# Ordering of the prologue's query and max-score steps, the attention-to-MoE hand-over on every engine, and the weight and routing-weight transposes

A Trainium2 kernel in raw Bass, reviewed for correctness before it was run.

## The reference

~~~python
import numpy as np
import jax
import jax.numpy as jnp
def _softmax(x, axis=-1):
    return jax.nn.softmax(x, axis=axis)
def _gelu(x):
    return jax.nn.gelu(x, approximate=True)
def _silu(x):
    return jax.nn.silu(x)
def _sigmoid(x):
    return jax.nn.sigmoid(x)
def _layernorm(x, axis=-1, eps=1e-05):
    m = jnp.mean(x, axis=axis, keepdims=True)
    v = jnp.var(x, axis=axis, keepdims=True)
    return (x - m) / jnp.sqrt(v + eps)
def _scatter_add(tgt, idx, src, axis=0):
    return tgt.at[idx].add(src)
def _segment_sum(src, seg, n):
    return jax.ops.segment_sum(src, seg, n)
kernel_name = 'mk_xattn_ffn_d1_seqx_r8_5ba744'
def setup_inputs(seed: int=0):
    np.random.seed(seed)
    _w = jnp.asarray
    def _rec_inputs():
        import jax
        import jax.numpy as jnp
        _rk = jax.random.key(seed)
        x = -7.109e-05 + 0.9999 * jax.random.normal(jax.random.fold_in(_rk, 1), (16, 256, 128), jnp.float32)
        _lenS = 256 - jax.random.randint(jax.random.fold_in(_rk, 7), (16,), 0, max(1, 256 // 4) + 1, jnp.int32)
        _lenS2 = 1601 - jax.random.randint(jax.random.fold_in(_rk, 8), (16,), 0, max(1, 1601 // 4) + 1, jnp.int32)
        _ctx_768P = jax.random.normal(jax.random.fold_in(_rk, 11), (16, 16, 96), jnp.float32)
        _ctx_768c = jax.random.dirichlet(jax.random.fold_in(_rk, 511), 0.3 * jnp.ones((16,), jnp.float32), (16, 1601))
        _ctx_768t = jnp.einsum('bsk,bkd->bsd', _ctx_768c, _ctx_768P)
        _ctx_768t = _ctx_768t * jax.lax.rsqrt(jnp.mean(jnp.square(_ctx_768t)) + 1e-12) * 0.953939
        ctx_768 = 0.000486113 + 1.00014 * (_ctx_768t + 0.3 * jax.random.normal(jax.random.fold_in(_rk, 611), (16, 1601, 96), jnp.float32))
        return (x, ctx_768)
    x, ctx_768 = _rec_inputs()
    def _L0_xattn_setup():
        import jax, jax.numpy as jnp
        import numpy as np
        HEADS = 16
        DIM_HEAD = 64
        SCALE = DIM_HEAD ** (-0.5)
        key = jax.random.key(seed)
        ks = jax.random.split(key, 7)
        B, Nq, Dq = (16, 512, 128)
        Nc, Dc = (77, 96)
        inner = HEADS * DIM_HEAD
        return {'x': jax.random.normal(ks[0], (B, Nq, Dq), jnp.float32), 'context': jax.random.normal(ks[1], (B, Nc, Dc), jnp.float32), 'Wq': jax.random.normal(ks[2], (Dq, inner), jnp.float32) * Dq ** (-0.5), 'Wk': jax.random.normal(ks[3], (Dc, inner), jnp.float32) * Dc ** (-0.5), 'Wv': jax.random.normal(ks[4], (Dc, inner), jnp.float32) * Dc ** (-0.5), 'Wo': jax.random.normal(ks[5], (inner, Dq), jnp.float32) * inner ** (-0.5), 'bo': jnp.zeros((Dq,), jnp.float32)}
    _L0_xattn_all = _L0_xattn_setup()
    _L0_xattn_in = {k: v for k, v in _L0_xattn_all.items() if k in ('Wq', 'Wk', 'Wv', 'Wo', 'bo')}
    del _L0_xattn_all
    def _L0_ffn_setup():
        import jax, jax.numpy as jnp
        import numpy as np
        from jax import lax
        B, S, H = (2, 128, 128)
        I = 64
        E = 32
        TOP_K = 4
        N_GROUP = 4
        TOPK_GROUP = 2
        SCALE = 2.5
        N_SHARED = 2
        SH_I = I * N_SHARED
        def _route(tokens, router_weight, router_bias):
            logits = tokens.astype(jnp.float32) @ router_weight.astype(jnp.float32).T
            scores = jax.nn.sigmoid(logits)
            sfc = scores + router_bias[None, :]
            T = tokens.shape[0]
            grp = sfc.reshape(T, N_GROUP, E // N_GROUP)
            group_scores = lax.top_k(grp, 2)[0].sum(-1)
            _, gidx = lax.top_k(group_scores, TOPK_GROUP)
            gmask = jax.nn.one_hot(gidx, N_GROUP, dtype=sfc.dtype).sum(1)
            smask = jnp.broadcast_to(gmask[:, :, None], (T, N_GROUP, E // N_GROUP)).reshape(T, E)
            tmp = jnp.where(smask > 0, sfc, 0.0)
            _, topk_idx = lax.top_k(tmp, TOP_K)
            topk_w = jnp.take_along_axis(scores, topk_idx, axis=1)
            topk_w = topk_w / (topk_w.sum(-1, keepdims=True) + 1e-20)
            topk_w = topk_w * SCALE
            return (topk_idx, topk_w)
        key = jax.random.key(seed)
        ks = jax.random.split(key, 10)
        std = 0.02
        return {'hidden_states': jax.random.normal(ks[0], (B, S, H), jnp.float32), 'router_weight': jax.random.normal(ks[1], (E, H), jnp.float32) * std, 'router_bias': jnp.zeros((E,), jnp.float32), 'gate_w': jax.random.normal(ks[2], (E, I, H), jnp.float32) * std, 'up_w': jax.random.normal(ks[3], (E, I, H), jnp.float32) * std, 'down_w': jax.random.normal(ks[4], (E, H, I), jnp.float32) * std, 'shared_gate_w': jax.random.normal(ks[5], (SH_I, H), jnp.float32) * std, 'shared_up_w': jax.random.normal(ks[6], (SH_I, H), jnp.float32) * std, 'shared_down_w': jax.random.normal(ks[7], (H, SH_I), jnp.float32) * std}
    _L0_ffn_all = _L0_ffn_setup()
    _L0_ffn_in = {k: v for k, v in _L0_ffn_all.items() if k in ('router_weight', 'router_bias', 'gate_w', 'up_w', 'down_w', 'shared_gate_w', 'shared_up_w', 'shared_down_w')}
    del _L0_ffn_all
    return {'x': x, 'ctx_768': ctx_768, 'L0_xattn_Wq': _L0_xattn_in['Wq'], 'L0_xattn_Wk': _L0_xattn_in['Wk'], 'L0_xattn_Wv': _L0_xattn_in['Wv'], 'L0_xattn_Wo': _L0_xattn_in['Wo'], 'L0_xattn_bo': _L0_xattn_in['bo'], 'L0_ffn_router_weight': _L0_ffn_in['router_weight'], 'L0_ffn_router_bias': _L0_ffn_in['router_bias'], 'L0_ffn_gate_w': _L0_ffn_in['gate_w'], 'L0_ffn_up_w': _L0_ffn_in['up_w'], 'L0_ffn_down_w': _L0_ffn_in['down_w'], 'L0_ffn_shared_gate_w': _L0_ffn_in['shared_gate_w'], 'L0_ffn_shared_up_w': _L0_ffn_in['shared_up_w'], 'L0_ffn_shared_down_w': _L0_ffn_in['shared_down_w']}
def reference(x, ctx_768, L0_xattn_Wq, L0_xattn_Wk, L0_xattn_Wv, L0_xattn_Wo, L0_xattn_bo, L0_ffn_router_weight, L0_ffn_router_bias, L0_ffn_gate_w, L0_ffn_up_w, L0_ffn_down_w, L0_ffn_shared_gate_w, L0_ffn_shared_up_w, L0_ffn_shared_down_w):
    import jax
    import jax.numpy as jnp
    def _L0_xattn_ref(x, context, Wq, Wk, Wv, Wo, bo):
        import jax, jax.numpy as jnp
        import numpy as np
        HEADS = 16
        DIM_HEAD = 64
        SCALE = DIM_HEAD ** (-0.5)
        B, Nq, _ = x.shape
        Nc = context.shape[1]
        q = (x @ Wq).reshape(B, Nq, HEADS, DIM_HEAD).transpose(0, 2, 1, 3)
        k = (context @ Wk).reshape(B, Nc, HEADS, DIM_HEAD).transpose(0, 2, 1, 3)
        v = (context @ Wv).reshape(B, Nc, HEADS, DIM_HEAD).transpose(0, 2, 1, 3)
        sim = jnp.einsum('bhid,bhjd->bhij', q, k) * SCALE
        attn = jax.nn.softmax(sim, axis=-1)
        out = jnp.einsum('bhij,bhjd->bhid', attn, v)
        out = out.transpose(0, 2, 1, 3).reshape(B, Nq, HEADS * DIM_HEAD)
        return out @ Wo + bo
    def _L0_ffn_ref(hidden_states, router_weight, router_bias, gate_w, up_w, down_w, shared_gate_w, shared_up_w, shared_down_w):
        import jax, jax.numpy as jnp
        import numpy as np
        from jax import lax
        B, S, H = (2, 128, 128)
        I = 64
        E = 32
        TOP_K = 4
        N_GROUP = 4
        TOPK_GROUP = 2
        SCALE = 2.5
        N_SHARED = 2
        SH_I = I * N_SHARED
        def _route(tokens, router_weight, router_bias):
            logits = tokens.astype(jnp.float32) @ router_weight.astype(jnp.float32).T
            scores = jax.nn.sigmoid(logits)
            sfc = scores + router_bias[None, :]
            T = tokens.shape[0]
            grp = sfc.reshape(T, N_GROUP, E // N_GROUP)
            group_scores = lax.top_k(grp, 2)[0].sum(-1)
            _, gidx = lax.top_k(group_scores, TOPK_GROUP)
            gmask = jax.nn.one_hot(gidx, N_GROUP, dtype=sfc.dtype).sum(1)
            smask = jnp.broadcast_to(gmask[:, :, None], (T, N_GROUP, E // N_GROUP)).reshape(T, E)
            tmp = jnp.where(smask > 0, sfc, 0.0)
            _, topk_idx = lax.top_k(tmp, TOP_K)
            topk_w = jnp.take_along_axis(scores, topk_idx, axis=1)
            topk_w = topk_w / (topk_w.sum(-1, keepdims=True) + 1e-20)
            topk_w = topk_w * SCALE
            return (topk_idx, topk_w)
        tokens = hidden_states.reshape(-1, H)
        topk_idx, topk_w = _route(tokens, router_weight, router_bias)
        gate_vals = jax.nn.silu(jnp.einsum('th,eih->tei', tokens, gate_w))
        up_vals = jnp.einsum('th,eih->tei', tokens, up_w)
        hidden_vals = gate_vals * up_vals
        expert_out = jnp.einsum('tei,ehi->teh', hidden_vals, down_w)
        sel = jnp.take_along_axis(expert_out, topk_idx[:, :, None], axis=1)
        mixed = (sel * topk_w[:, :, None].astype(sel.dtype)).sum(1)
        mixed = mixed.reshape(hidden_states.shape)
        sg = jax.nn.silu(jnp.einsum('bsh,ih->bsi', hidden_states, shared_gate_w))
        su = jnp.einsum('bsh,ih->bsi', hidden_states, shared_up_w)
        shared = jnp.einsum('bsi,hi->bsh', sg * su, shared_down_w)
        return mixed + shared
    x = x + _L0_xattn_ref(_layernorm(x, axis=-1), ctx_768, L0_xattn_Wq, L0_xattn_Wk, L0_xattn_Wv, L0_xattn_Wo, L0_xattn_bo)
    x = x + _L0_ffn_ref(_layernorm(x, axis=-1), L0_ffn_router_weight, L0_ffn_router_bias, L0_ffn_gate_w, L0_ffn_up_w, L0_ffn_down_w, L0_ffn_shared_gate_w, L0_ffn_shared_up_w, L0_ffn_shared_down_w)
    return x
_drawn_inputs = setup_inputs
def setup_inputs(seed=0):
    import zlib
    import numpy as np
    out = dict(_drawn_inputs(seed))
    spreads = {'L0_xattn_bo': (0.0, 0.1), 'L0_ffn_router_bias': (0.0, 0.8)}
    factors = {'L0_ffn_router_weight': 8.0,
     'L0_ffn_gate_w': 8.0,
     'L0_ffn_up_w': 8.0,
     'L0_ffn_down_w': 8.0,
     'L0_ffn_shared_gate_w': 8.0,
     'L0_ffn_shared_up_w': 8.0,
     'L0_ffn_shared_down_w': 8.0}
    for name, (base, spread) in spreads.items():
        noise = np.random.default_rng([zlib.crc32(name.encode()), seed]).standard_normal(out[name].shape)
        drawn = base * np.exp(spread * noise) if base else spread * noise
        out[name] = jnp.asarray(drawn.astype(out[name].dtype))
    for name, factor in factors.items():
        out[name] = (out[name] * factor).astype(out[name].dtype)
    return out
~~~

## The kernel before

This version failed with a data race:

~~~text
PsumBankConflict: PSUM bank conflict (core 0): PE WRITE(side) and the earlier DVE READ(side) both use PSUM bank 6, partitions 0-31, and nothing orders them: the earlier instruction is DVE instruction #145 and engine PE is only synchronized with DVE instructions through #144. Two engines may not access one 2048-byte PSUM bank within the same 32-partition quadrant at the same time, reads included and whether or not their bytes overlap (here partitions 0-95 on DVE and 0-127 on PE): the bank is one single-ported RAM per partition and the hardware does not arbitrate. On trn2 the NEFF runs to completion and NRT reports TRAINIUM_NC_ERROR_TYPE_PSUM_COLLISION (NRT_EXEC_COMPLETED_WITH_ERR, code 1004), a colliding read can return corrupted data and a colliding Activation or DVE write is mostly dropped; measured for every pairing of a PE write, an Activation read or write and a DVE read or write in one block, clean across quadrants and across banks. Order the two with a semaphore wait, or put them on different banks. (neuron-cc's scheduler fences such pairs, in a pass concourse does not run; Tile serializes the accesses to each PSUM bank.)
Prior Instruction I-2748 : DVE TensorTensor wait:S[queries_hi_kept]>=2 out=[dt.float32r@qT_lo_set:[[2048, 96], [1, 1024]]] in=[dt.float32@side_set:[[1024, 96], [1, 1024]], dt.float32@qT_max_set:[[1024, 96], [1, 1024]]] op=AluOpType.subtract  update:S[queries_lo_kept]++1
[cut]
~~~

Parts that the change does not touch are left out, as marked.

~~~python
from contextlib import ExitStack
import concourse.bass as bass
from concourse import mybir
ALU = mybir.AluOpType
ACT = mybir.ActivationFunctionType
AX = mybir.AxisListType
F32 = mybir.dt.float32
F32R = mybir.dt.float32r
I32 = mybir.dt.int32
P = 128
BANK = 512
TOP_K, N_EGROUP, TOPK_EGROUP, ROUTE_SCALE = 4, 4, 2, 2.5
EPS = 1e-5
BIG = 1e30
def xattn_moe(nc, x, ctx, Wq, Wk, Wv, Wo, bo, router_w, router_b, gate_w, up_w, down_w,
              sh_gate_w, sh_up_w, sh_down_w, out):
    B, NQ, D = x.shape
    _, NC, DC = ctx.shape
    INNER = Wq.shape[1]
    DH = 64
    H = INNER // DH
    E, EI, _ = gate_w.shape
    SCALE = float(DH) ** -0.5
    assert D == P and NQ == 2 * P and H == 16 and EI * 2 == P and sh_gate_w.shape[0] == P
    GH = 4
    GQ = GH * NQ
    NGB = H // GH
    NG = B * NGB
    FULL = NC // P
    TAIL = NC - FULL * P
    S = FULL + 1
    QT = 4
    SPAD = NGB * QT
    MAXW = 402
    NKPAD = 4 * MAXW
    DOUBLES = NKPAD - NC
    NM = 2 * (GQ // P)
    T = B * NQ // P
    NCH = T // 4
    NP = E // 2 + 1
    YW = D + 1
    OW = DC + 1
    stack = ExitStack()
    with stack:
        def sb(where, name, shape, dt=F32):
            return where.enter_context(nc.sbuf_tensor(name, shape, dt))
        def sem(name):
            return stack.enter_context(nc.semaphore(name))
# ... lines 49 to 77 left out
        with ExitStack() as early:
# ... lines 79 to 82 left out
            WT = sb(early, "WT", [P, 3, P])
# ... lines 84 to 90 left out
        x2T_f = sb(moe, "x2T_f", [P, 2, BANK])
        w_nat = sb(moe, "w_nat", [P, 3, NP, P])
        gu_hi = sb(moe, "gu_hi", [P, 2, NP, P], F32R)
        gu_lo = sb(moe, "gu_lo", [P, 2, NP, P], F32R)
        dT = sb(moe, "dT", [P, NP, P])
        rw_nat = sb(moe, "rw_nat", [E, D])
        rwT = sb(moe, "rwT", [P, E])
# ... lines 98 to 118 left out
        st = stack.enter_context(nc.psum_tensor("st", [P, 2, 2, BANK], F32))
        op = stack.enter_context(nc.psum_tensor("op", [P, 2, BANK], F32))
        side = stack.enter_context(nc.psum_tensor("side", [P, 2, BANK], F32))
        s_x = sem("x_landed")
        s_w = sem("attn_weights_landed")
        s_nat = [sem("context_landed_even"), sem("context_landed_odd")]
        s_id = sem("identity_ready")
        s_set = sem("buffers_preset")
# ... lines 127 to 136 left out
        s_abk = sem("weight_products_kept")
        s_As = sem("A_staged")
        s_cs = sem("context_staged")
        s_cf = sem("context_turned")
        s_ch = sem("context_hi_kept")
        s_cd = sem("context_lo_kept")
        s_v = sem("values_split")
        s_qf = sem("queries_projected")
        s_qh = sem("queries_hi_kept")
        s_qd = sem("queries_lo_kept")
        s_mf = sem("max_scores_made")
        s_md = sem("max_scores_reduced")
        s_mc = sem("maxima_combined")
        s_tf = sem("maxima_turned")
        s_td = sem("maxima_kept")
        s_ml = sem("maxima_row_landed")
        s_qk = sem("scores_made")
        s_ex = sem("probabilities_made")
# ... lines 155 to 157 left out
        s_yf = sem("head_outputs_projected")
        s_yd = sem("head_outputs_added")
        s_mw = sem("moe_weights_landed")
        s_mp = sem("moe_constants_ready")
        s_kt = sem("moe_weights_turned")
        s_kh = sem("moe_weights_hi_kept")
        s_kd = sem("moe_weights_kept")
        s_lg = sem("router_logits_made")
        s_ls = sem("router_exponentials_kept")
# ... lines 167 to 172 left out
        s_wf = sem("routing_weights_turned")
        s_wk = sem("turned_routing_weights_kept")
        s_ga = sem("gate_made")
        s_up = sem("up_and_weights_made")
        s_si = sem("gate_activated")
        s_hd = sem("hidden_made")
        s_dn = sem("hidden_projected")
        s_fin = sem("chunk_finished")
        s_out = sem("chunk_stored")
        x_tok = x.rearrange("b (q p) d -> p (b q) d", p=P)
        out_tok = out.rearrange("b (q p) d -> p (b q) d", p=P)
        both = lambda t: t.rearrange("p a b -> p (a b)")
        a_ps, b_ps = (side[:, 1, :], op[:, 1, :]), (op[:, 0, :], st[:, 0, 1, :])
        def rows(s):
            return P if s < FULL else TAIL
        def groups(eng, body, before=None):
            with eng.Fori(0, B // 2) as bb:
                for par in range(2):
                    if before:
                        before(eng.snap(bb * 2 + par), bb, par)
                    with eng.Fori(0, NGB) as i:
                        body(eng.snap(bb * (2 * NGB) + (par * NGB) + i), bb * 2 + par, i, par)
        block = stack.enter_context(nc.Block())
        @block.sync
        def _(sp):
            sp.dma_start(x1[:, 2:T + 2, :], x_tok).then_inc(s_x, 16)
            def load_context(batch, par):
                src = ctx[batch, 0:FULL * P, :].rearrange("(p t) d -> p t d", t=FULL)
                sp.dma_start(nat[:, par, 0:FULL, :], src).then_inc(s_nat[par], 16)
                sp.dma_start(nat[0:TAIL, par, FULL, :], ctx[batch, FULL * P:NC, :]).then_inc(s_nat[par], 16)
                sp.dma_start(nat[TAIL:TAIL + DOUBLES, par, FULL, :],
                             ctx[batch, 0:DOUBLES, :]).then_inc(s_nat[par], 16)
            sp.wait_ge(s_set, 1)
            load_context(0, 0)
            sp.dma_start(Wq_sb[:, :], Wq).then_inc(s_w, 16)
            sp.dma_start(Wk_sb[:, :], Wk).then_inc(s_w, 16)
            sp.dma_start(Wv_sb[:, :], Wv).then_inc(s_w, 16)
            sp.dma_start(Wo_sb[:, :, :], Wo.rearrange("(c p) n -> p c n", p=P)).then_inc(s_w, 16)
            sp.dma_start(bo_rows[:, :], bo.rearrange("(a d) -> a d", a=1).to_broadcast([P, D])).then_inc(s_w, 16)
            load_context(1, 1)
            def send_max_row(count, slot):
                sp.wait_ge(s_td, count + 1)
                sp.dma_start(qT_hi[DC:OW, slot, :].bitcast(F32).rearrange("o (a b) -> o a b", b=P),
                             m_row[:, :].bitcast(F32)).then_inc(s_ml, 16)
            send_max_row(0, 0)
            def before(b, bb, par):
                sp.wait_ge(s_v, b * NGB + NGB)
                sp.wait_ge(s_cs, b * NGB + NGB)
                load_context((bb * 2 + (par + 2)) % B, par)
            def body(G, b, i, par):
                send_max_row(G + 1, (i + 1) % 2)
            groups(sp, body, before)
            sp.wait_ge(s_yd, 2 * NG + 2)
            for k, (w, shared) in enumerate(((gate_w, sh_gate_w), (up_w, sh_up_w))):
                for two in range(2):
                    src = w.rearrange("(c t) i h -> t i c h", t=2)[two]
                    sp.dma_start(w_nat[two * EI:(two + 1) * EI, k, 0:NP - 1, :], src).then_inc(s_mw, 16)
                sp.dma_start(w_nat[:, k, NP - 1, :], shared).then_inc(s_mw, 16)
            sp.dma_start(w_nat[:, 2, 0:NP - 1, :].rearrange("p c (t i) -> p (c t) i", t=2),
                         down_w.rearrange("e h i -> h e i")).then_inc(s_mw, 16)
            sp.dma_start(w_nat[:, 2, NP - 1, :], sh_down_w).then_inc(s_mw, 16)
            sp.dma_start(rw_nat[:, :], router_w).then_inc(s_mw, 16)
            sp.dma_start(rb_rows[:, :], router_b.rearrange("(a e) -> a e", a=1).to_broadcast([P, E])).then_inc(s_mw, 16)
            with sp.Fori(0, NCH) as c:
                sp.wait_ge(s_fin, c + 1)
                sp.dma_start(out_tok[:, bass.ds(c * 4, 4), :], x1[:, bass.ds(c * 4 + 2, 4), :]).then_inc(s_out, 16)
            sp.wait_ge(s_out, 16 * NCH)
        @block.gpsimd
        def _(pool):
            steps = [0]
            def link(ins):
                steps[0] += 1
                ins.then_inc(s_plink, 1)
                pool.wait_ge(s_plink, steps[0])
            link(pool.memset(ident[:, :], 0.0))
            pool.affine_select(out=ident[:, :], in_=ident[:, :], compare_op=ALU.not_equal, fill=1.0,
                               base=0, pattern=[[-1, P]], channel_multiplier=1).then_inc(s_id, 1)
            pool.wait_ge(s_id, 1)
            def stage_A(count, g):
                pool.wait_ge(s_qf, count)
                pool.tensor_copy(A_stage[:, :, :], A_all[:, bass.ds(g * GH, GH), :]).then_inc(s_As, 1)
            def quarter(count, i, par):
                tiles = bass.ds(i * QT, QT)
                pool.wait_ge(s_cf, count)
                pool.tensor_copy(c_stage[:, :, :], nat[:, par, tiles, :]).then_inc(s_cs, 1)
            def split_values(count, i, par):
                tiles = bass.ds(i * QT, QT)
                pool.tensor_copy(v_hi[:, par, tiles, 0:DC], nat[:, par, tiles, :]).then_inc(s_vh, 1)
                pool.wait_ge(s_vh, count + 1)
                pool.tensor_tensor(v_lo[:, par, tiles, 0:DC], nat[:, par, tiles, :],
                                   v_hi[:, par, tiles, 0:DC].bitcast(F32), ALU.subtract).then_inc(s_v, 1)
            pool.wait_ge(s_nat[0], 48)
            with pool.Fori(0, NGB) as i:
                quarter(i, i, 0)
                split_values(i, i, 0)
            pool.wait_ge(s_abk, H // 2)
            stage_A(0, 0)
            def body(G, b, i, par):
                stage_A(G + 1, (i + 1) % NGB)
                pool.wait_ge(s_nat[1 - par], (b // 2) * 48 + 48 * (par + 1))
                quarter(G + NGB, i, 1 - par)
                pool.wait_ge(s_pv, G * S)
                split_values(G + NGB, i, 1 - par)
            groups(pool, body)
            pool.wait_ge(s_yd, 2 * NG + 2)
            link(pool.memset(sel_plain[:, :, :], 0.0))
            pick = sel_plain[:, :, :].rearrange("p c (t i) -> p c t i", t=2)
            for base in (0, -E):
                link(pool.affine_select(out=pick, in_=pick, compare_op=ALU.not_equal, fill=1.0, base=base,
                                        pattern=[[-2, E // 2], [-1, 2], [0, EI]], channel_multiplier=1))
            pool.tensor_copy(sel[:, :, :], sel_plain[:, :, :]).then_inc(s_mp, 1)
            link(pool.iota(turn_i[:, :], pattern=[[-1, E]], base=E, channel_multiplier=0))
            pool.tensor_copy(turn[:, :], turn_i[:, :]).then_inc(s_mp, 1)
            pool.memset(w_cat[:, :, 2 * E:P], 0.0).then_inc(s_mp, 1)
        @block.tensor
        def _(pe):
            pe.wait_ge(s_id, 1)
            def turn_tokens(count, keep_psum=st):
                for u in range(2):
                    k = count + u
                    pe.wait_ge(s_xn, k + 1)
                    if u == 0:
                        pe.wait_ge(s_xT, count)
                    for t in range(4):
                        mm = pe.transpose(st[:, u, 0, t * P:(t + 1) * P], xn[:, u, t, :], ident[:, :])
# ... lines 298 to 321 left out
            def project_queries(g, batch):
                pe.wait_ge(s_As, g + 1)
                for h in range(GH):
                    mm = pe.matmul(side[0:DC, h // 2, (h % 2) * NQ:(h % 2 + 1) * NQ], A_stage[:, h, :],
                                   xnT[:, bass.ds(batch * NQ, NQ)], start=True, stop=True)
                mm.then_inc(s_qf, 1)
            def max_scores(g, k, par):
                pe.wait_ge(s_md, g * NM + k)
                if k == 0:
                    pe.wait_ge(s_qh, g * 2 + 2)
                for j in range(2):
                    mm = pe.matmul(side[:, j, 0:MAXW], qT_max[:, (k // 2) * P:(k // 2 + 1) * P],
                                   cT_hi[0:DC, par, ((k % 2) * 2 + j) * MAXW:((k % 2) * 2 + j + 1) * MAXW],
                                   start=True, stop=True)
                mm.then_inc(s_mf, 1)
            def turn_maxima(g):
                pe.wait_ge(s_mc, g + 1)
                pe.transpose(side[0:NM // 2, 0, 0:P], m_neg[:, :], ident[:, :]).then_inc(s_tf, 1)
            with pe.Fori(0, NGB) as i:
                pe.wait_ge(s_cd, i)
                turn_context(i)
            pe.wait_ge(s_cd, NGB)
            pe.wait_ge(s_set, 11)
            pe.wait_ge(s_xT, NCH)
            project_queries(0, 0)
            for k in range(NM):
                max_scores(0, k, 0)
            turn_maxima(0)
            def scores(G, s, i, par):
                m = rows(s)
                keys = slice(s * P, s * P + m)
                for j in range(2):
                    cols = slice(j * BANK, (j + 1) * BANK)
                    o = st[0:m, s % 2, j, :]
                    pe.matmul(o, cT_hi[:, par, keys], qT_hi[:, i % 2, cols], start=True, stop=False)
                    pe.matmul(o, cT_hi[0:DC, par, keys], qT_lo[:, i % 2, cols], start=False, stop=False)
                    mm = pe.matmul(o, cT_lo[:, par, keys], qT_hi[0:DC, i % 2, cols], start=False, stop=True)
                mm.then_inc(s_qk, 1)
            def weigh(s, par):
                m = rows(s)
                for j in range(2):
                    cols = slice(j * BANK, (j + 1) * BANK)
                    o = op[0:OW, j, :]
                    pe.matmul(o, v_hi[0:m, par, s, :], p_hi[0:m, s % 4, cols], start=(s == 0), stop=False)
                    pe.matmul(o, v_hi[0:m, par, s, :], p_lo[0:m, s % 4, cols], start=False, stop=False)
                    mm = pe.matmul(o, v_lo[0:m, par, s, :], p_hi[0:m, s % 4, cols], start=False,
# ... lines 368 to 376 left out
            def body(G, b, i, par):
                n = pe.snap(G * S)
                def qk(s):
                    if s == 0:
                        pe.wait_ge(s_qd, G + 1)
                        pe.wait_ge(s_ml, G * 16 + 16)
                        pe.wait_ge(s_ex, n)
                    elif s >= 2:
                        pe.wait_ge(s_ex, n + (s - 1))
                    scores(G, s, i, par)
                def pv(s):
                    if s == 0:
                        pe.wait_ge(s_v, b * NGB + NGB)
                        pe.wait_ge(s_oe, G)
                    pe.wait_ge(s_lo, n + (s + 1))
                    weigh(s, par)
                qk(0)
                pe.wait_ge(s_td, G + 1)
                turn_context(G + NGB)
                qk(1)
                pe.wait_ge(s_cd, G + (NGB + 1))
                project_queries(G + 1, bb_next(b, i))
                qk(2)
                pv(0)
                qk(3)
                pe.wait_ge(s_qd, G + 2)
                pe.wait_ge(s_oe, G)
                project_heads(G * 2, 0, (i + (NGB - 1)) % NGB)
                pv(1)
                pe.wait_ge(s_yd, G * 2 + 1)
                project_heads(G * 2 + 1, 1, (i + (NGB - 1)) % NGB)
                k = 0
                next_par = (par + (i + 1) // NGB) % 2
                for s in range(4, S):
                    qk(s)
                    if k < NM:
                        if k == 0:
                            pe.wait_ge(s_yd, G * 2 + 2)
                        max_scores(G + 1, k, next_par)
                        k += 1
                    pv(s - 2)
                    if k < NM:
                        max_scores(G + 1, k, next_par)
                        k += 1
                turn_maxima(G + 1)
                pv(S - 2)
                pv(S - 1)
            def bb_next(b, i):
                return b + (i + 1) // NGB
            groups(pe, body)
            pe.wait_ge(s_td, NG + 1)
            pe.wait_ge(s_oe, NG)
            project_heads(2 * NG, 0, NGB - 1)
            pe.wait_ge(s_yd, 2 * NG + 1)
            project_heads(2 * NG + 1, 1, NGB - 1)
            pe.wait_ge(s_yd, 2 * NG + 2)
            pe.wait_ge(s_mw, 160)
            turns = [(k, c) for k in range(3) for c in range(NP)]
            pe.transpose(side[:, 0, 0:E], rw_nat[:, :], ident[0:E, 0:E]).then_inc(s_kt, 1)
            for n0 in range(0, len(turns), 4):
                j = n0 // 4
                pe.wait_ge(s_kd, max(j - 1, 0) + 1)
                for t, (k, c) in enumerate(turns[n0:n0 + 4]):
                    mm = pe.transpose(op[:, j % 2, t * P:(t + 1) * P], w_nat[:, k, c, :], ident[:, :])
                mm.then_inc(s_kt, 1)
            with pe.Fori(0, NCH // 2) as k:
                turn_tokens(k * 2 + NCH)
                for u in range(2):
                    pe.wait_ge(s_x2f, (k * 2 + (u + 1)) * 2)
                    pe.wait_ge(s_ls, k * 2 + u)
                    for t in range(4):
                        mm = pe.matmul(side[:, 0, t * E:(t + 1) * E], x2T_f[:, u, t * P:(t + 1) * P],
                                       rwT[:, :], start=True, stop=True)
                    mm.then_inc(s_lg, 1)
            for c in range(NCH):
                pe.wait_ge(s_rt, c + 1)
                for t in range(4):
                    mm = pe.transpose(side[:, 1, t * P:(t + 1) * P], w_cat[:, t, :], ident[:, :])
                mm.then_inc(s_wf, 1)
            pe.wait_ge(s_wk, NCH)
            gate_ps, up_ps, rep_ps = st[:, 0], st[:, 1], side
            with pe.Fori(0, NCH) as c:
                n = pe.snap(c * NP)
                chunk = bass.ds(c * BANK, BANK)
                def three(o, k, p):
                    pe.matmul(o, gu_hi[:, k, p, :], x2T_hi[:, chunk], start=True, stop=False)
                    pe.matmul(o, gu_hi[:, k, p, :], x2T_lo[:, chunk], start=False, stop=False)
                    return pe.matmul(o, gu_lo[:, k, p, :], x2T_hi[:, chunk], start=False, stop=True)
                def down(p):
                    pe.wait_ge(s_hd, n + (p + 1))
                    if p == 0:
                        pe.wait_ge(s_fin, c)
                    for t in range(4):
                        mm = pe.matmul(op[:, 0, t * P:(t + 1) * P], hid[:, p % 3, t * P:(t + 1) * P],
                                       dT[:, p, :], start=(p == 0 and t == 0), stop=(p == NP - 1),
                                       skip_group_check=True)
                    mm.then_inc(s_dn, 1)
                for p in range(NP):
                    if p != 1:
                        pe.wait_ge(s_si, n + max(p - 1, 0))
                    three(gate_ps[:, p % 2, :], 0, p).then_inc(s_ga, 1)
                    if p != 1:
                        pe.wait_ge(s_hd, n + max(p - 1, 0))
                    mm = three(up_ps[:, p % 2, :], 1, p)
                    if p < NP - 1:
                        mm = pe.matmul(rep_ps[:, p % 2, :], sel[:, p, :], wT[:, chunk], start=True, stop=True)
                    mm.then_inc(s_up, 1)
                    if p >= 1:
                        down(p - 1)
                down(NP - 1)
        @block.scalar
        def _(act):
# ... lines 489 to 503 left out
            act.wait_ge(s_set, 11)
            with act.Fori(0, NGB) as i:
                context_hi(i, i, 0)
            queries_hi(0, 0)
            def body(G, b, i, par):
                n = act.snap(G * S)
                def exp(s):
                    m = rows(s)
                    act.wait_ge(s_qk, n + (s + 1))
                    if s >= 2:
                        act.wait_ge(s_lo, n + (s - 1))
                    act.activation(p_full[0:m, s % 2, :], both(st[0:m, s % 2]), ACT.Exp, scale=SCALE)
                    if s >= 4:
                        act.wait_ge(s_pv, n + (s - 3))
                    act.activation(p_hi[0:m, s % 4, :], both(st[0:m, s % 2]), ACT.Exp,
                                   scale=SCALE).then_inc(s_ex, 1)
                exp(0)
                context_hi(G + NGB, i, 1 - par)
                exp(1)
                queries_hi(G + 1, (i + 1) % 2)
                for s in range(2, S):
                    exp(s)
                act.wait_ge(s_pv, n + S)
                act.activation(oT[:, :], both(op[0:OW]), ACT.Copy).then_inc(s_oe, 1)
            groups(act, body)
            act.wait_ge(s_yd, 2 * NG + 2)
            act.wait_ge(s_var, 2)
            act.activation(std[:, :], var[:, :], ACT.Sqrt).then_inc(s_std, 1)
            for j in range((3 * NP + 3) // 4):
                act.wait_ge(s_kt, j + 2)
                lo, hi = 4 * j, min(4 * j + 4, 3 * NP)
                cut = min(max(2 * NP, lo), hi)
                gu = gu_hi[:, :, :, :].rearrange("p a b c -> p (a b) c")
                src = op[:, j % 2, :].rearrange("p (a b) -> p a b", b=P)
                if cut > lo:
                    act.activation(gu[:, lo:cut, :], src[:, 0:cut - lo, :], ACT.Copy).then_inc(s_kh, 1)
                if hi > cut:
                    act.activation(dT[:, cut - 2 * NP:hi - 2 * NP, :], src[:, cut - lo:hi - lo, :],
                                   ACT.Copy).then_inc(s_kh, 1)
            with act.Fori(0, NCH // 2) as k:
                for u in range(2):
                    act.wait_ge(s_xt, k * 2 + (NCH + u + 1))
                    act.wait_ge(s_lg, k * 2)
                    act.activation(x2T_f[:, u, :], st[:, u, 0, :], ACT.Copy).then_inc(s_x2f, 1)
                    act.activation(x2T_hi[:, bass.ds(k * (2 * BANK) + u * BANK, BANK)], st[:, u, 0, :],
                                   ACT.Copy).then_inc(s_x2f, 1)
                for u in range(2):
                    act.wait_ge(s_lg, k * 2 + (u + 1))
                    act.activation(score[:, bass.ds(k * 8 + u * 4, 4), :],
                                   side[:, 0, 0:4 * E].rearrange("p (a b) -> p a b", b=E),
                                   ACT.Exp, scale=-1.0).then_inc(s_ls, 1)
            for c in range(NCH):
                act.wait_ge(s_wf, c + 1)
                act.activation(wT[:, c * BANK:(c + 1) * BANK], side[:, 1, :], ACT.Copy).then_inc(s_wk, 1)
            with act.Fori(0, NCH) as c:
                n = act.snap(c * NP)
                for p in range(NP):
                    act.wait_ge(s_ga, n + (p + 1))
                    if p != 1:
                        act.wait_ge(s_hd, n + max(p - 1, 0))
                    act.activation(act_g[:, p % 2, :], st[:, 0, p % 2, :], ACT.Silu).then_inc(s_si, 1)
        @block.vector
        def _(dve):
# ... lines 567 to 586 left out
            def normalise(k, u, base):
# ... lines 588 to 592 left out
                ins.then_inc(s_xn, 1)
            for k, (ap, value) in enumerate((
                    (nat[:, :, :, :], 0.0), (B_all[DC:OW, :, :], 0.0), (cT_hi[DC:OW, :, :].bitcast(F32), 1.0),
                    (v_hi[:, :, :, DC:OW].bitcast(F32), 1.0), (v_lo[:, :, :, DC:OW].bitcast(F32), 0.0),
# ... lines 597 to 627 left out
            def queries_lo(g, slot):
                dve.wait_ge(s_qh, g * 2 + 2)
                dve.tensor_tensor(qT_lo[:, slot, :], both(side[0:DC, :, :]),
                                  qT_max[:, :].bitcast(F32), ALU.subtract).then_inc(s_qd, 1)
            def reduce_max(g, k):
                dve.wait_ge(s_mf, g * NM + (k + 1))
                dve.tensor_reduce(m_part[:, k:k + 1], side[:, :, 0:MAXW], AX.XY, ALU.max).then_inc(s_md, 1)
            def combine_max(g):
                dve.wait_ge(s_md, g * NM + NM)
                dve.tensor_reduce(m_neg[:, :], m_part[:, :].rearrange("p (a b) -> p a b", b=2), AX.X,
                                  ALU.max, negate=True).then_inc(s_mc, 1)
            def keep_max_rows(g):
                dve.wait_ge(s_tf, g + 1)
                dve.wait_ge(s_ml, g * 16)
                dve.tensor_copy(m_row[:, :], side[0:NM // 2, 0, 0:P]).then_inc(s_td, 1)
            def add_heads(count, batch1):
# ... lines 644 to 658 left out
                dve.wait_ge(s_rc, count * 3 + 3)
                dve.sem_inc(s_yd, 1)
            with dve.Fori(0, NGB) as i:
                context_lo(i, i, 0)
            queries_lo(0, 0)
# ... lines 664 to 667 left out
            def body(G, b, i, par):
                n = dve.snap(G * S)
                def lo(s):
                    m = rows(s)
                    dve.wait_ge(s_ex, n + (s + 1))
                    dve.tensor_tensor(p_lo[0:m, s % 4, :], p_full[0:m, s % 2, :],
                                      p_hi[0:m, s % 4, :].bitcast(F32), ALU.subtract).then_inc(s_lo, 1)
                batch1 = b + (i + (NGB - 1)) // NGB
                lo(0)
                context_lo(G + NGB, i, 1 - par)
                lo(1)
                queries_lo(G + 1, (i + 1) % 2)
                add_heads(G * 2, batch1)
                lo(2)
                add_heads(G * 2 + 1, batch1)
                k = 0
                for s in range(4, S):
                    lo(s - 1)
                    for _ in range(2):
                        if k < NM:
                            reduce_max(G + 1, k)
                            k += 1
                    if k == NM:
                        k += 1
                        combine_max(G + 1)
                keep_max_rows(G + 1)
                lo(S - 1)
            groups(dve, body)
            add_heads(2 * NG, B)
            add_heads(2 * NG + 1, B)
            layernorm_stats(1, 2)
            dve.wait_ge(s_kt, 1)
            dve.tensor_copy(rwT[:, :], side[:, 0, 0:E]).then_inc(s_kd, 1)
            kept = 0
            for j in range((3 * NP + 3) // 4):
                lo, hi = 4 * j, min(4 * j + 4, 3 * NP)
                cut = min(max(2 * NP, lo), hi)
                kept += (cut > lo) + (hi > cut)
                dve.wait_ge(s_kh, kept)
                if cut > lo:
                    fh = gu_hi[:, :, :, :].rearrange("p a b c -> p (a b) c")
                    fl = gu_lo[:, :, :, :].rearrange("p a b c -> p (a b) c")
                    src = op[:, j % 2, :].rearrange("p (a b) -> p a b", b=P)
                    dve.tensor_tensor(fl[:, lo:cut, :], src[:, 0:cut - lo, :],
                                      fh[:, lo:cut, :].bitcast(F32), ALU.subtract).then_inc(s_kd, 1)
                else:
                    dve.sem_inc(s_kd, 1)
            with dve.Fori(0, NCH // 2) as k:
                for u in range(2):
                    normalise(k, u, NCH)
                for u in range(2):
                    dve.wait_ge(s_x2f, (k * 2 + (u + 1)) * 2)
                    cols = bass.ds(k * (2 * BANK) + u * BANK, BANK)
                    dve.tensor_tensor(x2T_lo[:, cols], st[:, u, 0, :], x2T_hi[:, cols].bitcast(F32),
                                      ALU.subtract).then_inc(s_xT, 1)
            dve.wait_ge(s_ls, NCH)
            dve.wait_ge(s_mp, 3)
            by_group = lambda t: t.rearrange("p t (g e) -> p (t g) e", g=N_EGROUP)
            flat = lambda t: t.rearrange("p t g -> p (t g)")
            wide = lambda t, e: flat(t).rearrange("p (a b) -> p a b", b=1).to_broadcast([P, T * N_EGROUP, e])
            tok = lambda t: t.rearrange("p (a b) -> p a b", b=1).to_broadcast([P, T, E])
            exp = lambda t: t.rearrange("p (a b) -> p a b", a=1).to_broadcast([P, T, E])
            EG = E // N_EGROUP
            link(dve.tensor_scalar(ra[:, :, :], score[:, :, :], 1.0, None, ALU.add))
            link(dve.reciprocal(score[:, :, :], ra[:, :, :]))
            link(dve.tensor_tensor(sfc[:, :, :], score[:, :, :], exp(rb_rows[:, :]), ALU.add))
            link(dve.tensor_reduce(flat(g1[:, :, :]), by_group(sfc[:, :, :]), AX.X, ALU.max))
            link(dve.tensor_tensor(by_group(ra[:, :, :]), by_group(sfc[:, :, :]), wide(g1[:, :, :], EG), ALU.is_equal))
            link(dve.tensor_reduce(flat(g3[:, :, :]), by_group(ra[:, :, :]), AX.X, ALU.add))
            link(dve.scalar_tensor_tensor(rb[:, :, :], ra[:, :, :], -BIG, sfc[:, :, :], ALU.mult, ALU.add))
            link(dve.tensor_reduce(flat(g2[:, :, :]), by_group(rb[:, :, :]), AX.X, ALU.max))
            link(dve.tensor_scalar(g3[:, :, :], g3[:, :, :], 1.5, None, ALU.is_gt))
            link(dve.scalar_tensor_tensor(gr[:, :, :], g3[:, :, :], -BIG * 2, g2[:, :, :], ALU.mult, ALU.add))
            link(dve.tensor_scalar(g3[:, :, :], g3[:, :, :], -1.0, BIG * 2, ALU.add, ALU.mult))
            link(dve.tensor_tensor(g3[:, :, :], g3[:, :, :], g1[:, :, :], ALU.add))
            link(dve.tensor_tensor(g2[:, :, :], g3[:, :, :], gr[:, :, :], ALU.max))
            link(dve.tensor_tensor(g1[:, :, :], g1[:, :, :], g2[:, :, :], ALU.add))
            link(dve.memset(gr[:, :, :], 0.0))
# ... lines 746 to 754 left out
            for _ in range(TOP_K):
                link(dve.tensor_reduce(r1[:, :], sfc[:, :, :], AX.X, ALU.max))
                link(dve.tensor_tensor(ra[:, :, :], sfc[:, :, :], tok(r1[:, :]), ALU.is_equal))
                link(dve.tensor_tensor(ra[:, :, :], ra[:, :, :], exp(turn[:, :]), ALU.mult))
                link(dve.tensor_reduce(r1[:, :], ra[:, :, :], AX.X, ALU.max))
                link(dve.tensor_tensor(ra[:, :, :], ra[:, :, :], tok(r1[:, :]), ALU.is_equal))
                link(dve.tensor_tensor(rc[:, :, :], rc[:, :, :], ra[:, :, :], ALU.add))
                link(dve.scalar_tensor_tensor(sfc[:, :, :], ra[:, :, :], -BIG, sfc[:, :, :], ALU.mult, ALU.add))
            link(dve.tensor_tensor(ra[:, :, :], score[:, :, :], rc[:, :, :], ALU.mult))
            link(dve.tensor_reduce(r1[:, :], ra[:, :, :], AX.X, ALU.add))
            link(dve.tensor_scalar(r1[:, :], r1[:, :], 1e-20, None, ALU.add))
            link(dve.reciprocal(r1[:, :], r1[:, :]))
            link(dve.tensor_tensor(ra[:, :, :], ra[:, :, :], tok(r1[:, :]), ALU.mult))
            link(dve.tensor_scalar(ra[:, :, :], ra[:, :, :], ROUTE_SCALE, None, ALU.mult))
            link(dve.tensor_copy(w_r[:, :, :], ra[:, :, :]))
            link(dve.tensor_tensor(rb[:, :, :], ra[:, :, :], w_r[:, :, :].bitcast(F32), ALU.subtract))
            for c in range(NCH):
                if c:
                    dve.wait_ge(s_wf, c)
                tiles = slice(4 * c, 4 * c + 4)
                link(dve.tensor_copy(w_cat[:, :, 0:E], w_r[:, tiles, :].bitcast(F32)))
                dve.tensor_copy(w_cat[:, :, E:2 * E], rb[:, tiles, :]).then_inc(s_rt, 1)
                if c:
                    dve.wait_ge(s_wk, c)
            with dve.Fori(0, NCH) as c:
                n = dve.snap(c * NP)
                for p in range(NP):
                    dve.wait_ge(s_si, n + (p + 1))
                    dve.wait_ge(s_up, n + (p + 1))
                    dve.wait_ge(s_dn, n + max(p - 1, 0))
                    if p < NP - 1:
                        dve.tensor_tensor(gu_mul[:, p % 2, :], st[:, 1, p % 2, :], act_g[:, p % 2, :],
                                          ALU.mult).then_inc(s_gm, 1)
                        dve.wait_ge(s_gm, c * (NP - 1) + (p + 1))
                        dve.tensor_tensor(hid[:, p % 3, :], side[:, p % 2, :], gu_mul[:, p % 2, :],
                                          ALU.mult).then_inc(s_hd, 1)
                    else:
                        dve.tensor_tensor(hid[:, p % 3, :], st[:, 1, p % 2, :], act_g[:, p % 2, :],
                                          ALU.mult).then_inc(s_hd, 1)
                dve.wait_ge(s_dn, n + NP)
                tiles = bass.ds(c * 4 + 2, 4)
                dve.tensor_tensor(x1[:, tiles, :], op[:, 0, :].rearrange("p (a b) -> p a b", b=P),
                                  x1[:, tiles, :], ALU.add).then_inc(s_fin, 1)
_INS = ['x', 'ctx_768', 'L0_xattn_Wq', 'L0_xattn_Wk', 'L0_xattn_Wv', 'L0_xattn_Wo', 'L0_xattn_bo',
        'L0_ffn_router_weight', 'L0_ffn_router_bias', 'L0_ffn_gate_w', 'L0_ffn_up_w', 'L0_ffn_down_w',
        'L0_ffn_shared_gate_w', 'L0_ffn_shared_up_w', 'L0_ffn_shared_down_w']
def kernel(**inputs):
# ... lines 802 to 806 left out
    for name in _INS:
        a = np.ascontiguousarray(inputs[name])
        arrays[f"in_{name}"] = a
        args.append(nc.dram_tensor(f"in_{name}", a.shape, mybir.dt.from_np(a.dtype), kind="ExternalInput").ap())
    out = nc.dram_tensor("out_x", inputs["x"].shape, F32, kind="ExternalOutput").ap()
# ... lines 812 to 815 left out
~~~

## The change

The change closes the reported PSUM conflict by making TensorE wait until the low part of the first queries is kept before it writes max scores into `side`. It also gives every engine that writes MoE buffers one common gate, `after_attention`, which covers the last head outputs, the last Pool work and the last DMAs. The 13 weight-transpose rounds now come from one table, `wturns`, so TensorE waits exactly for the ScalarE and VectorE reads of the bank it is about to reuse. The wait that protects `side[:, 1]` in the routing-weight transposes moves from VectorE to TensorE, the engine that writes the bank.

~~~diff
--- before.py
+++ after.py
@@ -191,8 +191,23 @@
                     if before:
                         before(eng.snap(bb * 2 + par), bb, par)
                     with eng.Fori(0, NGB) as i:
                         body(eng.snap(bb * (2 * NGB) + (par * NGB) + i), bb * 2 + par, i, par)
+        wturns = []
+        hi_kept, lo_kept = 0, 1
+        for lo in range(0, 3 * NP, 4):
+            hi = min(lo + 4, 3 * NP)
+            cut = min(max(2 * NP, lo), hi)
+            hi_kept += (cut > lo) + (hi > cut)
+            lo_kept += cut > lo
+            wturns.append((lo, cut, hi, hi_kept, lo_kept))
+        def after_attention(eng):
+            eng.wait_ge(s_yd, 2 * NG + 2)
+            eng.wait_ge(s_v, NG + NGB)
+            eng.wait_ge(s_As, NG + 1)
+            eng.wait_ge(s_ml, 16 * NG + 16)
+            for par in range(2):
+                eng.wait_ge(s_nat[par], 48 * (B // 2 + 1))
         block = stack.enter_context(nc.Block())
         @block.sync
         def _(sp):
             sp.dma_start(x1[:, 2:T + 2, :], x_tok).then_inc(s_x, 16)
@@ -221,9 +236,9 @@
                 load_context((bb * 2 + (par + 2)) % B, par)
             def body(G, b, i, par):
                 send_max_row(G + 1, (i + 1) % 2)
             groups(sp, body, before)
-            sp.wait_ge(s_yd, 2 * NG + 2)
+            after_attention(sp)
             for k, (w, shared) in enumerate(((gate_w, sh_gate_w), (up_w, sh_up_w))):
                 for two in range(2):
                     src = w.rearrange("(c t) i h -> t i c h", t=2)[two]
                     sp.dma_start(w_nat[two * EI:(two + 1) * EI, k, 0:NP - 1, :], src).then_inc(s_mw, 16)
@@ -273,9 +288,9 @@
                 quarter(G + NGB, i, 1 - par)
                 pool.wait_ge(s_pv, G * S)
                 split_values(G + NGB, i, 1 - par)
             groups(pool, body)
-            pool.wait_ge(s_yd, 2 * NG + 2)
+            after_attention(pool)
             link(pool.memset(sel_plain[:, :, :], 0.0))
             pick = sel_plain[:, :, :].rearrange("p c (t i) -> p c t i", t=2)
             for base in (0, -E):
                 link(pool.affine_select(out=pick, in_=pick, compare_op=ALU.not_equal, fill=1.0, base=base,
@@ -343,8 +358,9 @@
             pe.wait_ge(s_cd, NGB)
             pe.wait_ge(s_set, 11)
             pe.wait_ge(s_xT, NCH)
             project_queries(0, 0)
+            pe.wait_ge(s_qd, 1)
             for k in range(NM):
                 max_scores(0, k, 0)
             turn_maxima(0)
             def scores(G, s, i, par):
@@ -432,12 +448,13 @@
             pe.wait_ge(s_yd, 2 * NG + 2)
             pe.wait_ge(s_mw, 160)
             turns = [(k, c) for k in range(3) for c in range(NP)]
             pe.transpose(side[:, 0, 0:E], rw_nat[:, :], ident[0:E, 0:E]).then_inc(s_kt, 1)
-            for n0 in range(0, len(turns), 4):
-                j = n0 // 4
-                pe.wait_ge(s_kd, max(j - 1, 0) + 1)
-                for t, (k, c) in enumerate(turns[n0:n0 + 4]):
+            for j, (lo, cut, hi, _, _) in enumerate(wturns):
+                if j >= 2:
+                    pe.wait_ge(s_kh, wturns[j - 2][3])
+                    pe.wait_ge(s_kd, wturns[j - 2][4])
+                for t, (k, c) in enumerate(turns[lo:hi]):
                     mm = pe.transpose(op[:, j % 2, t * P:(t + 1) * P], w_nat[:, k, c, :], ident[:, :])
                 mm.then_inc(s_kt, 1)
             with pe.Fori(0, NCH // 2) as k:
                 turn_tokens(k * 2 + NCH)
@@ -449,8 +466,10 @@
                                        rwT[:, :], start=True, stop=True)
                     mm.then_inc(s_lg, 1)
             for c in range(NCH):
                 pe.wait_ge(s_rt, c + 1)
+                if c:
+                    pe.wait_ge(s_wk, c)
                 for t in range(4):
                     mm = pe.transpose(side[:, 1, t * P:(t + 1) * P], w_cat[:, t, :], ident[:, :])
                 mm.then_inc(s_wf, 1)
             pe.wait_ge(s_wk, NCH)
@@ -525,15 +544,13 @@
                     exp(s)
                 act.wait_ge(s_pv, n + S)
                 act.activation(oT[:, :], both(op[0:OW]), ACT.Copy).then_inc(s_oe, 1)
             groups(act, body)
-            act.wait_ge(s_yd, 2 * NG + 2)
+            after_attention(act)
             act.wait_ge(s_var, 2)
             act.activation(std[:, :], var[:, :], ACT.Sqrt).then_inc(s_std, 1)
-            for j in range((3 * NP + 3) // 4):
+            for j, (lo, cut, hi, _, _) in enumerate(wturns):
                 act.wait_ge(s_kt, j + 2)
-                lo, hi = 4 * j, min(4 * j + 4, 3 * NP)
-                cut = min(max(2 * NP, lo), hi)
                 gu = gu_hi[:, :, :, :].rearrange("p a b c -> p (a b) c")
                 src = op[:, j % 2, :].rearrange("p (a b) -> p a b", b=P)
                 if cut > lo:
                     act.activation(gu[:, lo:cut, :], src[:, 0:cut - lo, :], ACT.Copy).then_inc(s_kh, 1)
@@ -694,25 +711,20 @@
                 lo(S - 1)
             groups(dve, body)
             add_heads(2 * NG, B)
             add_heads(2 * NG + 1, B)
+            after_attention(dve)
             layernorm_stats(1, 2)
             dve.wait_ge(s_kt, 1)
             dve.tensor_copy(rwT[:, :], side[:, 0, 0:E]).then_inc(s_kd, 1)
-            kept = 0
-            for j in range((3 * NP + 3) // 4):
-                lo, hi = 4 * j, min(4 * j + 4, 3 * NP)
-                cut = min(max(2 * NP, lo), hi)
-                kept += (cut > lo) + (hi > cut)
-                dve.wait_ge(s_kh, kept)
+            fh = gu_hi[:, :, :, :].rearrange("p a b c -> p (a b) c")
+            fl = gu_lo[:, :, :, :].rearrange("p a b c -> p (a b) c")
+            for j, (lo, cut, hi, kept, _) in enumerate(wturns):
                 if cut > lo:
-                    fh = gu_hi[:, :, :, :].rearrange("p a b c -> p (a b) c")
-                    fl = gu_lo[:, :, :, :].rearrange("p a b c -> p (a b) c")
+                    dve.wait_ge(s_kh, kept)
                     src = op[:, j % 2, :].rearrange("p (a b) -> p a b", b=P)
                     dve.tensor_tensor(fl[:, lo:cut, :], src[:, 0:cut - lo, :],
                                       fh[:, lo:cut, :].bitcast(F32), ALU.subtract).then_inc(s_kd, 1)
-                else:
-                    dve.sem_inc(s_kd, 1)
             with dve.Fori(0, NCH // 2) as k:
                 for u in range(2):
                     normalise(k, u, NCH)
                 for u in range(2):
@@ -773,10 +785,8 @@
                     dve.wait_ge(s_wf, c)
                 tiles = slice(4 * c, 4 * c + 4)
                 link(dve.tensor_copy(w_cat[:, :, 0:E], w_r[:, tiles, :].bitcast(F32)))
                 dve.tensor_copy(w_cat[:, :, E:2 * E], rb[:, tiles, :]).then_inc(s_rt, 1)
-                if c:
-                    dve.wait_ge(s_wk, c)
             with dve.Fori(0, NCH) as c:
                 n = dve.snap(c * NP)
                 for p in range(NP):
                     dve.wait_ge(s_si, n + (p + 1))
~~~

## The check

The check is the build for the chip, then a run in the instruction-level simulator with its race detector on. The run must end, and the outputs must be finite and agree with the reference within bounds. The ways it can end:

A. it passes
B. a data race: two accesses to the same memory (SBUF, PSUM or DRAM) that nothing orders, a PSUM bank conflict among them
C. a semaphore race: a wait that different increments can meet, or an increment or clear that is not ordered with a wait and can change what the wait sees
D. deadlock or hang: instructions wait on each other for ever, whether the build finds the cycle, the simulator stops, or the run times out
E. NaN or inf turns up in an output or on the way
F. wrong values: finite, but they differ from the reference by more than the check allows
G. a read of memory that was never written or still holds another tile's data, or an access out of bounds
H. the build refuses the kernel: no space, an operand or instruction that the hardware rules do not allow, or a check of the builder such as low-precision accumulation
I. the chip stops the program with an error

## The review, before the run

Sizes used below: NG=64, NGB=4, S=13, NM=16, NCH=8, NP=17, B=16.

**Reported conflict.** `project_queries(0, 0)` fills both `side` banks. ScalarE reads them in `queries_hi`, and VectorE then reads them in `queries_lo`. The new `pe.wait_ge(s_qd, 1)` stands before the first `max_scores`. `queries_lo(0)` needs only `s_qh` ≥ 2, so no cycle arises. Inside `body`, `pe.wait_ge(s_qd, G + 2)` already precedes `project_heads`, and `s_yd` ≥ 2G+2 precedes `max_scores`.

**`side` through one group.**
- `s_td` ≥ G+1 precedes `turn_context`.
- `s_cd` ≥ G+5 precedes `project_queries`.
- Each `max_scores` waits for `s_md` of the previous reduce.
- `turn_maxima` waits for `s_mc`.

Every writer follows the last reader.

**`st`, `op` and the probability buffers.**
- `qk(0)` waits for `s_ex` ≥ n, and later steps for n+s-1, which matches two `st` slots.
- `pv(0)` waits for `s_oe` ≥ G.
- `p_full` and `p_hi` are guarded by `s_lo` and `s_pv`. The first steps of a group are covered through `pv(12)`, which precedes the next `scores` on TensorE.

**Progress.** VectorE makes 16 reduces over s=4..11, then `combine_max`. TensorE makes 16 `max_scores` over the same steps. `keep_max_rows` needs `turn_maxima`, which TensorE issues before `pv(11)`, so `lo(12)` and `pv(12)` can follow.

**`after_attention` totals.**
- `s_yd`: 128 in the loop plus 2 gives 130.
- `s_v`: 4+64=68.
- `s_As`: 1+64=65.
- `s_ml`: 65·16=1040.
- `s_nat[par]`: 48+8·48=432, equal to 48·9.

All are reached and none overshoots. The gate includes the final `load_context` into slot 1, which no Pool wait consumes. TensorE has no gate, but it waits for `s_yd` and for `s_mw` ≥ 160 (ten DMAs), and it writes only PSUM.

**`wturns`.**
- There are 13 rounds over 51 blocks. Round 8 splits at 34.
- `hi_kept` runs 1..8, 10, 11..14.
- `lo_kept` runs 2..10 and then stays at 10.
- ScalarE and VectorE make the same numbers of increments, with the `rwT` copy as the first `s_kd`. Removing the `sem_inc` therefore matches the table.
- Round j waits for both readers of round j-2, which used the same `op` bank. Rounds 0 and 1 are covered by `s_oe` ≥ NG.
- `rwT` is known to TensorE at round 2, through `s_kd` ≥ 2.

**Token turns and logits.** `s_xT` ≥ 8+2k covers the VectorE reads, and through `s_x2f` the ScalarE reads, of `st[:, u, 0]`. `s_ls` guards `side[:, 0]`.

**Routing weights.**
- TensorE now waits for `s_wk` ≥ c before rewriting `side[:, 1]`.
- VectorE reuses `w_cat` only after `s_wf` ≥ c.
- Dropping VectorE's `s_wk` wait is safe, because TensorE waits for `s_wk` ≥ 8 before the expert loop.

**Expert loop.**
- Each of `s_ga`, `s_si`, `s_up`, `s_hd` and `s_dn` rises 17 per chunk, and `s_gm` rises 16. The waits match.
- The gate banks follow `s_si`; the up and `side` banks follow `s_hd`.
- `hid` has three slots and waits for `down(p-2)`, which is stricter than needed.
- `op[:, 0]` reuse waits for `s_fin`.
- Only one matmul per chunk starts the accumulation in that bank. It clears the bits of the whole bank, as the Trainium skill's PSUM page describes, so the other three column blocks overwrite at p=0.

**Build and numerics.** The change adds and removes waits and removes a sequencer increment; the transposes and operand shapes stay the same. The high/low splits, the fp32 router logits and the tie handling in the top-k read correctly in the lines shown.

**Least trust.** The bodies of `project_heads`, `add_heads`, `turn_context` and `layernorm_stats` are not shown, and the earlier run stopped before most of them ran in the main loop. `project_queries(64, 16)` needs `xnT` to hold a seventeenth batch of columns, and that allocation is not shown. Router near-ties among 4096 tokens are a small numeric risk.

Chances: A 0.72, B 0.10, C 0.02, D 0.03, E 0.02, F 0.06, G 0.03, H 0.01, I 0.01.

Forecast: A

## The result

The version passed the check.

## Why

**Reported conflict.** The printed DVE instruction carries `wait:S[queries_hi_kept]>=2` and `S[queries_lo_kept]++1`. `queries_lo` waits for `g * 2 + 2`, so the value 2 means g=0, the call `queries_lo(0, 0)`. It reads `side[0:DC, :, :]`, partitions 0-95.

The first `max_scores` wrote `side[:, j, 0:MAXW]` with only `s_md` ≥ 0 and `s_qh` ≥ 2 before it. Those order TensorE after ScalarE's read, not after VectorE's. `pe.wait_ge(s_qd, 1)` supplies the missing edge. `queries_lo(0, 0)` itself waits only for `s_qh`, which does not depend on any max score, so no cycle forms. The earlier run failed without this line and the later one passed with it, among other changes.

**The same pair in the loop.** `pe.wait_ge(s_qd, G + 2)` precedes `project_heads`, and `max_scores` comes later in TensorE's order, so only the prologue lacked the edge.

**`after_attention`.** Some of the last work had no consumer in the lines shown:
- `s_v` ends at 4+64=68, while its largest shown wait before the gate is 64.
- `s_ml` ends at 65·16=1040, against a largest wait of 1024.
- `s_nat[1]` ends at 432, against a largest wait of 384.

Waiting for `s_yd` alone therefore did not cover the last value splits, the last maxima row or the last context load. The gate's numbers equal the totals exactly. A count one batch too high, such as `48 * (B // 2 + 2)`, would never be met (not run). VectorE's gate must stand after both final `add_heads` calls: before them `s_yd` is 128, and VectorE itself supplies the last two (not run).

**Weight turns.** Round j reuses `op[:, j % 2]` and waits for `wturns[j - 2][3]` and `wturns[j - 2][4]`. Round 8 splits at block 34, so `s_kh` stands at 10 after it, and `s_kd` stops at 10. Had `lo_kept` started at 0, each `s_kd` wait would be one short, and TensorE could overwrite a bank VectorE was still reading (not run).

The removed `dve.sem_inc(s_kd, 1)` was more than a count. In round 9 it could raise `s_kd` to 10 while round 8's subtraction was still in flight, and TensorE's round 10 waited for exactly 10. This is a reading of the old code; the earlier run stopped at another fault.

**Routing-weight turns.** In the old order VectorE raised `s_rt` and only then waited for `s_wk`. TensorE's write c into `side[:, 1]` therefore followed ScalarE's read of c-2, not of c-1. `pe.wait_ge(s_wk, c)` on TensorE closes that. VectorE still protects `w_cat` with `dve.wait_ge(s_wf, c)`, so dropping its own `s_wk` wait loses nothing.

**Expert loop.** It is unchanged, and the passing run covers it. `pe.wait_ge(s_wk, NCH)` stands before it and orders its first writes to `side` after the last routing read.

**Not settled.** No run leaves out one part at a time, so only the prologue conflict is shown by an error. Whether the other old orders would have been reported is not run. The numeric margin is not printed, and the bodies of `project_heads`, `add_heads` and `layernorm_stats` are vouched for only by the pass.

## On a chip

Nothing shown ran on a chip. The routing scores come from `ACT.Exp`, and the Trainium skill's page "ScalarE: Activation LUTs" reports for it errors of up to 165 ULP measured on [1,2) and 187 ULP computed over [-10,10], so a near-tie among experts could resolve differently from the reference. How the float32r high/low products round on the chip rests on nothing shown.

## The review in hindsight

The forecast was right. The deciding step was the first: it named the two readers of `side` after `project_queries(0, 0)`, matched the new `s_qd` wait to the later one, and checked that "`queries_lo(0)` needs only `s_qh` ≥ 2". The totals behind `after_attention` and the tables of `wturns` were worked out with real numbers and hold.

Two arguments were thinner than they could be. "Removing the `sem_inc` therefore matches the table" is only a count; it does not say that the bare increment could run ahead of round 8's subtraction. The line on `qk`, "later steps for n+s-1", skips step 1, which has no wait of its own. Step 1 is covered because `pe.wait_ge(s_ex, n)` at step 0 already takes in every exponential of the previous group.

The parts it trusted least were left-out bodies, the extent of `xnT` and router near-ties. The run shows no fault in them.

## What to carry to other kernels

When a PSUM bank has two readers, the next writer must be ordered after each of them, by its own wait or through another engine's; check the prologue apart from the loop, because an edge that exists in the loop may be missing before it. Put the wait on the engine that overwrites, or, if another engine does the waiting, before the signal with which it releases the overwrite. Do not let the increment of a `sem_inc` or nop, with neither a wait for the earlier work nor an explicit drain in front of it, stand in for an engine's completion: the Trainium skill's PSUM page says such an increment can fire while earlier work is in flight. At a phase change, compare each semaphore's final total with its largest wait, since the difference is work that no wait on that semaphore covers, and check whether anything else orders it.
